# GNN attention and residual layer-norm kernel: regrouping the projection matmuls by PSUM bank, with changes to waits on the Pool and Vector engines

A Trainium2 kernel in raw Bass, reviewed for correctness before it was run.

## The reference

~~~python
import numpy as np
import jax
import jax.numpy as jnp
def _softmax(x, axis=-1):
    return jax.nn.softmax(x, axis=axis)
def _gelu(x):
    return jax.nn.gelu(x, approximate=True)
def _silu(x):
    return jax.nn.silu(x)
def _sigmoid(x):
    return jax.nn.sigmoid(x)
def _layernorm(x, axis=-1, eps=1e-05):
    m = jnp.mean(x, axis=axis, keepdims=True)
    v = jnp.var(x, axis=axis, keepdims=True)
    return (x - m) / jnp.sqrt(v + eps)
def _scatter_add(tgt, idx, src, axis=0):
    return tgt.at[idx].add(src)
def _segment_sum(src, seg, n):
    return jax.ops.segment_sum(src, seg, n)
kernel_name = 'mk_gnn_resnorm_d1_gnn_r64_d28176'
def setup_inputs(seed: int=0):
    np.random.seed(seed)
    _w = jnp.asarray
    def _rec_inputs():
        import jax
        import jax.numpy as jnp
        _gk = jax.random.key(seed)
        x = -0.000202 + 1 * jax.random.normal(jax.random.fold_in(_gk, 1), (100000, 64), jnp.float32)
        src = jax.random.randint(jax.random.fold_in(_gk, 2), (50000,), 0, 100000, jnp.int32)
        dst = jnp.minimum((100000 * jax.random.uniform(jax.random.fold_in(_gk, 3), (50000,)) ** 2.0).astype(jnp.int32), 99999)
        _o = jnp.argsort(dst, stable=True)
        src = src[_o]
        dst = dst[_o]
        edge_attr_16 = -5.3897e-05 + 0.999841 * jax.random.normal(jax.random.fold_in(_gk, 12), (50000, 16), jnp.float32)
        return (x, src, dst, edge_attr_16)
    x, src, dst, edge_attr_16 = _rec_inputs()
    def _L0_gnn_setup():
        import jax, jax.numpy as jnp
        import numpy as np
        N_NODES = 100000
        N_EDGES = 25000
        D_IN = 64
        D_OUT = 64
        D_EDGE = 16
        NEG_SLOPE = 0.01
        LN_EPS = 1e-05
        key = jax.random.key(seed)
        ks = jax.random.split(key, 8)
        x = jax.random.normal(ks[0], (N_NODES, D_IN), dtype=jnp.float32)
        edge_attr = jax.random.normal(ks[1], (N_EDGES, D_EDGE), dtype=jnp.float32)
        W1 = jax.random.normal(ks[2], (D_OUT, D_IN + D_EDGE), dtype=jnp.float32) * 0.1
        W2 = jax.random.normal(ks[3], (D_OUT, D_IN), dtype=jnp.float32) * 0.1
        att_l = jax.random.normal(ks[4], (D_OUT,), dtype=jnp.float32) * 0.1
        att_r = jax.random.normal(ks[5], (D_IN,), dtype=jnp.float32) * 0.1
        bias = jnp.zeros((D_OUT,), dtype=jnp.float32)
        ln_gamma = jnp.ones((D_OUT,), dtype=jnp.float32)
        ln_beta = jnp.zeros((D_OUT,), dtype=jnp.float32)
        src = jax.random.randint(ks[6], (N_EDGES,), 0, N_NODES)
        dst = jax.random.randint(ks[7], (N_EDGES,), 0, N_NODES)
        return {'x': x, 'edge_attr': edge_attr, 'W1': W1, 'W2': W2, 'att_l': att_l, 'att_r': att_r, 'bias': bias, 'ln_gamma': ln_gamma, 'ln_beta': ln_beta, 'src': src, 'dst': dst}
    _L0_gnn_all = _L0_gnn_setup()
    _L0_gnn_in = {k: v for k, v in _L0_gnn_all.items() if k in ('W1', 'W2', 'att_l', 'att_r', 'bias', 'ln_gamma', 'ln_beta')}
    del _L0_gnn_all
    return {'x': x, 'src': src, 'dst': dst, 'edge_attr_16': edge_attr_16, 'L0_gnn_W1': _L0_gnn_in['W1'], 'L0_gnn_W2': _L0_gnn_in['W2'], 'L0_gnn_att_l': _L0_gnn_in['att_l'], 'L0_gnn_att_r': _L0_gnn_in['att_r'], 'L0_gnn_bias': _L0_gnn_in['bias'], 'L0_gnn_ln_gamma': _L0_gnn_in['ln_gamma'], 'L0_gnn_ln_beta': _L0_gnn_in['ln_beta']}
def reference(x, src, dst, edge_attr_16, L0_gnn_W1, L0_gnn_W2, L0_gnn_att_l, L0_gnn_att_r, L0_gnn_bias, L0_gnn_ln_gamma, L0_gnn_ln_beta):
    import jax
    import jax.numpy as jnp
    def _L0_gnn_ref(x, edge_attr, W1, W2, att_l, att_r, bias, ln_gamma, ln_beta, src, dst):
        import jax, jax.numpy as jnp
        import numpy as np
        N_NODES = 100000
        N_EDGES = 25000
        D_IN = 64
        D_OUT = 64
        D_EDGE = 16
        NEG_SLOPE = 0.01
        LN_EPS = 1e-05
        N = x.shape[0]
        x_t = x @ W2.T
        ar = (x * att_r).sum(-1)
        er = ar[dst]
        f_srt = jnp.concatenate([x[src], edge_attr], axis=-1) @ W1.T
        el = (f_srt * att_l).sum(-1)
        e = jax.nn.leaky_relu(er + el, NEG_SLOPE)
        e_max = jax.ops.segment_max(e, dst, num_segments=N)
        ex = jnp.exp(e - e_max[dst])
        denom = jax.ops.segment_sum(ex, dst, num_segments=N)
        alpha = ex / denom[dst]
        m = x_t[src] * alpha[:, None]
        h = jax.ops.segment_sum(m, dst, num_segments=N)
        out = h + bias
        mu = out.mean(-1, keepdims=True)
        var = ((out - mu) ** 2).mean(-1, keepdims=True)
        out = (out - mu) * jax.lax.rsqrt(var + LN_EPS) * ln_gamma + ln_beta
        return out
    x = _layernorm(x + _L0_gnn_ref(x, edge_attr_16, L0_gnn_W1, L0_gnn_W2, L0_gnn_att_l, L0_gnn_att_r, L0_gnn_bias, L0_gnn_ln_gamma, L0_gnn_ln_beta, src, dst), axis=-1)
    return x
_drawn_inputs = setup_inputs
def setup_inputs(seed=0):
    import zlib
    import numpy as np
    out = dict(_drawn_inputs(seed))
    spreads = {'L0_gnn_bias': (0.0, 0.1), 'L0_gnn_ln_gamma': (1.0, 0.2), 'L0_gnn_ln_beta': (0.0, 0.1)}
    factors = {}
    for name, (base, spread) in spreads.items():
        noise = np.random.default_rng([zlib.crc32(name.encode()), seed]).standard_normal(out[name].shape)
        drawn = base * np.exp(spread * noise) if base else spread * noise
        out[name] = jnp.asarray(drawn.astype(out[name].dtype))
    for name, factor in factors.items():
        out[name] = (out[name] * factor).astype(out[name].dtype)
    return out
~~~

## The kernel before

This version failed with a data race:

~~~text
PsumBankConflict: PSUM bank conflict (core 0): PE WRITE(psX0) and the earlier PE WRITE(psX0) both use PSUM bank 4, partitions 0-31, and nothing orders them: the earlier instruction is PE instruction #12 and engine PE is only synchronized with PE instructions through #10. PSUM collision: two Tensor Engine matmuls from different row tiles (stationary operands at SBUF partitions 0 and 64, tiling mode 64x128) write the same PSUM bank quadrant (partitions 0-127 and 0-127) without ordering. The PE array runs different row tiles of one tiling mode concurrently; on trn2 this is NRT error 1004 (PSUM_COLLISION) at 4 or more fp32 columns per matmul and silently wrong sums at 1-2 columns. Order the two with a semaphore wait, or put them on different banks. (neuron-cc's scheduler fences such pairs, in a pass concourse does not run; Tile serializes the accesses to each PSUM bank.)
Prior Instruction I-648 :  PE Matmult out=[dt.float32@psX0_set:[[1024, 128], [1, 65]]] in=[dt.float32@wc_set:[[65, 64], [1, 65]], dt.float32@xsT0_set:[[896, 64], [1, 128]]] start_tensor_calc=False stop_tensor_calc=False tile_size=(64, 128) tile_position=(0, 0) 
Current Instruction I-649 :  PE Matmult out=[dt.float32@psX0_set+65:[[1024, 128], [1, 65]]] in=[dt.float32@wc_set+4160:[[65, 64], [1, 65]], dt.float32@xsT0_set+57344:[[896, 64], [1, 128]]] start_tensor_calc=False stop_tensor_calc=False tile_size=(64, 128) tile_position=(64, 0) 
~~~

~~~python
import concourse.bass as bass
from concourse import mybir
from contextlib import ExitStack
def gnn_resnorm(nc, x, src, dst, edge_attr, W1, W2, att_l, att_r, bias, gamma, beta, out):
    f32, i32 = mybir.dt.float32, mybir.dt.int32
    ALU, ACT, AX = mybir.AluOpType, mybir.ActivationFunctionType, mybir.AxisListType.X
    P = 128
    NODES, D = x.shape
    EDGES, DE = edge_attr.shape
    GC = 14
    GROUPS = 28
    COLS = GC * GROUPS
    FULLP = EDGES // COLS
    REST = EDGES - FULLP * COLS
    assert FULLP == P - 1 and 0 < REST <= COLS
    J = 28
    BLOCKS = GROUPS
    LASTN = NODES - (BLOCKS - 1) * P * J
    LJ = 32
    LP = LASTN // LJ
    assert LP * LJ == LASTN and LP <= P
    JM = max(J, LJ)
    H = GC // 2
    E1 = D + 1
    EPS, SLOPE = 1e-5, 0.01
    BIG = 1e30
    FD = 40
    FAR = 1 << 20
    spill = nc.dram_tensor("xdst_rows", (P, COLS * D), f32).ap()
    def dense(t, b, last):
        if last:
            return t[(BLOCKS - 1) * P * J:NODES, :].rearrange("(p j) f -> p j f", p=LP)
        return t[bass.ds(b * (P * J), P * J), :].rearrange("(p j) f -> p j f", p=P)
    def group(t, g, n=GC):
        return t[:, bass.ds(g * n, n)]
    ctx = ExitStack()
    with ctx:
        def sb(name, shape, dt=f32):
            return ctx.enter_context(nc.sbuf_tensor(name, shape, dt))
        def sem(name):
            return ctx.enter_context(nc.semaphore(name))
        def pair(name):
            return [sem(f"{name}{b}") for b in range(2)]
        ident = sb("ident", [P, P])
        ones = sb("ones", [P, P])
        eps = sb("eps", [P, 1])
        later = sb("later", [P, P])
        w1 = sb("w1", [D, D + DE])
        w2 = sb("w2", [D, 2 * D])
        w1d = sb("w1d", [D, 2 * D])
        centre = sb("centre", [D, D])
        al = sb("al", [D, 1])
        alrep = sb("alrep", [D, P])
        rows = sb("rows", [P, 4, D])
        arow, brow, grow, erow = (rows[:, k, :] for k in range(4))
        vrow = sb("vrow", [P, D + DE])
        wc = sb("wc", [P, E1])
        brep = sb("brep", [1, H, E1])
        crow = sb("crow", [P, D])
        sc = sb("sc", [P, 8])
        srci = sb("srci", [P, COLS], i32)
        dsti = sb("dsti", [P, COLS], i32)
        dstg = sb("dstg", [P, COLS], i32)
        nxti = sb("nxti", [P, 1], i32)
        dstf = sb("dstf", [P, COLS])
        nxtf = sb("nxtf", [P, 1])
        el = sb("el", [P, COLS])
        er = sb("er", [P, COLS])
        s0 = sb("s0", [P, COLS])
        s1 = sb("s1", [P, COLS])
        pen = sb("pen", [P, COLS + 1])
        same = sb("same", [P, COLS + 1])
        isfirst = sb("isfirst", [P, COLS])
        scat = sb("scat", [P, COLS], i32)
        xt = sb("xt", [P, COLS, E1])
        idx = [sb(f"idx{b}", [P, 2, GC], i32) for b in range(2)]
        xs = [sb(f"xs{b}", [P, GC, D]) for b in range(2)]
        xd = [sb(f"xd{b}", [P, GC, D]) for b in range(2)]
        xsT = [sb(f"xsT{b}", [P, H, P]) for b in range(2)]
        xin = [sb(f"xin{b}", [P, JM, D]) for b in range(2)]
        yb = [sb(f"yb{b}", [P, JM, D]) for b in range(2)]
        work = sb("work", [P, GC, D])
        sq = sb("sq", [P, JM, D])
        st = sb("st", [P, 4, JM])
        tails = sb("tails", [P, 4, P])
        cand = sb("cand", [P, 2, P])
        gmax = sb("gmax", [P, 4])
        reach = sb("reach", [P, P])
        carry = sb("carry", [P, E1])
        psT = [ctx.enter_context(nc.psum_tensor(f"psT{b}", [P, 2, 512], f32)) for b in range(2)]
        psX = [ctx.enter_context(nc.psum_tensor(f"psX{b}", [P, 2, 512], f32)) for b in range(2)]
        s_const = sem("s_const")
        s_pads = sem("s_pads")
        s_load = sem("s_load")
        s_edge = sem("s_edge")
        s_attr = sem("s_attr")
        s_alrep = sem("s_alrep")
        s_wps = sem("s_wps")
        s_wsb = sem("s_wsb")
        s_attru = sem("s_attru")
        s_idx = pair("s_idx")
        s_gs = pair("s_gs")
        s_gd = pair("s_gd")
        s_tr = pair("s_tr")
        s_tc = pair("s_tc")
        s_xm = pair("s_xm")
        s_xc = pair("s_xc")
        s_er = pair("s_er")
        s_sp = pair("s_sp")
        s_xin = pair("s_xin")
        s_xu = pair("s_xu")
        s_yc = pair("s_yc")
        s_sq = pair("s_sq")
        s_y = pair("s_y")
        s_st = pair("s_st")
        s_var = pair("s_var")
        s_dev = pair("s_dev")
        s_bv = sem("s_bv")
        s_bd = sem("s_bd")
        s_v = sem("s_v")
        s_e = sem("s_e")
        s_ex = sem("s_ex")
        s_tail = sem("s_tail")
        s_tps = sem("s_tps")
        s_mul = sem("s_mul")
        s_run = sem("s_run")
        s_cps = sem("s_cps")
        s_re = pair("s_re")
        s_a = pair("s_a")
        s_asq = pair("s_asq")
        s_b = pair("s_b")
        s_bsq = pair("s_bsq")
        s_av = pair("s_av")
        s_ad = pair("s_ad")
        s_bvar = pair("s_bvar")
        s_bdev = pair("s_bdev")
        s_z = pair("s_z")
        s_sc = pair("s_sc")
        attr = xt[:, :, :].rearrange("p c f -> p (c f)")[:, 0:COLS * DE].rearrange("p (c f) -> p c f", f=DE)
        block = ctx.enter_context(nc.Block())
        class Steps:
            base, n = 0, 0
            def __call__(self, ins):
                ins.then_inc(s_v, 1)
                self.n += 1
                nc.vector.wait_ge(s_v, self.base + self.n)
        def sums_of(b):
            return xin[b][:, 0:GC, :]
        def over(row, n, width=D):
            return row.unsqueeze(1).broadcast_to([row.shape[0], n, width])
        def along(cols, width=D):
            return cols.unsqueeze(2).broadcast_to([cols.shape[0], cols.shape[1], width])
        @block.sync
        def _(sp):
            sp.dma_start(w1[:, :], W1).then_inc(s_load, 16)
            for k in range(2):
                sp.dma_start(w2[:, k * D:(k + 1) * D], W2).then_inc(s_load, 16)
                sp.dma_start(w1d[:, k * D:(k + 1) * D], W1[:, 0:D]).then_inc(s_load, 16)
            with nc.allow_non_contiguous_dma(reason="one number for each partition"):
                sp.dma_start(al[:, :], att_l.unsqueeze(1)).then_inc(s_load, 16)
            for k, row in enumerate((att_r, bias, gamma, beta)):
                sp.dma_start(rows[:, k, :], row.unsqueeze(0).broadcast_to([P, D])).then_inc(s_load, 16)
            sp.wait_ge(s_pads, 1)
            for to, a in ((srci, src), (dstg, dst), (dsti, dst)):
                sp.dma_start(to[0:FULLP, :],
                             a[0:FULLP * COLS].rearrange("(p c) -> p c", p=FULLP)).then_inc(s_edge, 16)
                sp.dma_start(to[FULLP:P, 0:REST],
                             a[FULLP * COLS:EDGES].rearrange("(p c) -> p c", p=1)).then_inc(s_edge, 16)
            with nc.allow_non_contiguous_dma(reason="one number for each partition"):
                sp.dma_start(nxti[0:FULLP, :], dst.unsqueeze(1)[COLS:EDGES:COLS, :]).then_inc(s_edge, 16)
            sp.dma_start(attr[0:FULLP], edge_attr[0:FULLP * COLS, :].rearrange("(p c) f -> p c f", p=FULLP)
                         ).then_inc(s_attr, 16)
            sp.dma_start(attr[FULLP:P, 0:REST, :], edge_attr[FULLP * COLS:EDGES, :].rearrange("(p c) f -> p c f", p=1)
                         ).then_inc(s_attr, 16)
            for b in range(2):
                sp.dma_start(xin[b][:, 0:J, :], dense(x, b, False)).then_inc(s_xin[b], 16)
            def stores(i, last):
                for b in range(2):
                    g = i * 2 + b
                    end = last and b == 1
                    np_, nj = (LP, LJ) if end else (P, J)
                    if not last:
                        sp.wait_ge(s_xu[b], i + 1)
                        sp.dma_start(xin[b][:, 0:J, :], dense(x, g + 2, False)).then_inc(s_xin[b], 16)
                    sp.wait_ge(s_er[b], i + 1)
                    sp.dma_start(group(spill, g, GC * D), xd[b][:, :, :].rearrange("p c f -> p (c f)")
                                 ).then_inc(s_sp[b], 16)
                    sp.wait_ge(s_y[b], i + 1)
                    sp.dma_start(dense(out, g, end), yb[b][0:np_, 0:nj, :]).then_inc(s_st[b], 16)
            pairs = GROUPS // 2
            with sp.Fori(0, pairs - 2) as i:
                stores(i, False)
            i = pairs - 2
            for b in range(2):
                sp.wait_ge(s_xu[b], i + 1)
                np_, nj = (LP, LJ) if b else (P, J)
                sp.dma_start(xin[b][0:np_, 0:nj, :], dense(x, 2 * i + b + 2, b == 1)).then_inc(s_xin[b], 16)
                sp.wait_ge(s_er[b], i + 1)
                sp.dma_start(group(spill, 2 * i + b, GC * D), xd[b][:, :, :].rearrange("p c f -> p (c f)")
                             ).then_inc(s_sp[b], 16)
                sp.wait_ge(s_y[b], i + 1)
                sp.dma_start(dense(out, 2 * i + b, False), yb[b][:, 0:J, :]).then_inc(s_st[b], 16)
            stores(pairs - 1, True)
            for b in range(2):
                sp.wait_ge(s_sp[b], 16 * pairs)
            for b in range(2):
                sp.dma_start(xd[b][:, :, :].rearrange("p c f -> p (c f)"), group(spill, b, GC * D)
                             ).then_inc(s_re[b], 16)
            with sp.Fori(0, pairs - 1) as i:
                for b in range(2):
                    sp.wait_ge(s_b[b], i + 1)
                    sp.dma_start(xd[b][:, :, :].rearrange("p c f -> p (c f)"), group(spill, i * 2 + b + 2, GC * D)
                                 ).then_inc(s_re[b], 16)
            for b in range(2):
                sp.wait_ge(s_st[b], 16 * pairs)
        @block.gpsimd
        def _(pool):
            nc.gpsimd.memset(srci[:, :], 0)
            nc.gpsimd.memset(dstg[:, :], 0)
            nc.gpsimd.memset(dsti[:, :], FAR)
            nc.gpsimd.memset(attr, 0.0)
            nc.gpsimd.memset(nxti[:, :], 2 * FAR).then_inc(s_pads, 1)
            nc.gpsimd.memset(ident[:, :], 0.0)
            nc.gpsimd.memset(ones[:, :], 1.0)
            nc.gpsimd.memset(eps[:, :], EPS)
            nc.gpsimd.memset(centre[:, :], -1.0 / D).then_inc(s_const, 1)
            pool.wait_ge(s_const, 1)
            nc.gpsimd.affine_select(out=ident[:, :], in_=ident[:, :], compare_op=ALU.not_equal, fill=1.0,
                                    base=0, pattern=[[1, P]], channel_multiplier=-1)
            nc.gpsimd.affine_select(out=later[:, :], in_=ones[:, :], compare_op=ALU.is_gt, fill=0.0,
                                    base=0, pattern=[[1, P]], channel_multiplier=-1)
            nc.gpsimd.affine_select(out=centre[:, :], in_=centre[:, :], compare_op=ALU.not_equal, fill=1.0 - 1.0 / D,
                                    base=0, pattern=[[1, D]], channel_multiplier=-1).then_inc(s_const, 1)
            def gathers(i):
                for b in range(2):
                    pool.wait_ge(s_idx[b], i + 1)
                    pool.wait_ge(s_tr[b], i)
                    pool.wait_ge(s_const, 1)
                    for k in range(GC):
                        nc.gpsimd.indirect_dma_start(xs[b][:, k, :], None, x[:, :], bass.IndirectOffsetOnAxis(
                            ap=idx[b][:, 0, k:k + 1], axis=0)).then_inc(s_gs[b], 16)
                    pool.wait_ge(s_sp[b], i * 16)
                    pool.wait_ge(s_const, 1)
                    for k in range(GC):
                        nc.gpsimd.indirect_dma_start(xd[b][:, k, :], None, x[:, :], bass.IndirectOffsetOnAxis(
                            ap=idx[b][:, 1, k:k + 1], axis=0)).then_inc(s_gd[b], 16)
            with pool.Fori(0, GROUPS // 2) as i:
                gathers(i)
            pool.wait_ge(s_ex, 1)
            nc.gpsimd.tensor_tensor(xt[:, :, FD:D], xt[:, :, FD:D], along(xt[:, :, D], D - FD), ALU.mult
                                    ).then_inc(s_mul, 1)
            for b in range(2):
                pool.wait_ge(s_st[b], 16 * (GROUPS // 2))
            with pool.Fori(0, GROUPS // 2) as i:
                for b in range(2):
                    pool.wait_ge(s_z[b], i + 1)
                    pool.wait_ge(s_const, 1)
                    for k in range(GC):
                        nc.gpsimd.indirect_dma_start(out[:, :], bass.IndirectOffsetOnAxis(
                            ap=idx[b][:, 0, k:k + 1], axis=0), yb[b][:, k, :], None,
                            bounds_check=NODES - 1, oob_is_err=False).then_inc(s_sc[b], 16)
            for b in range(2):
                pool.wait_ge(s_sc[b], 16 * GC * (GROUPS // 2))
        @block.scalar
        def _(act):
            def deviation(total):
                return nc.scalar.activation(total, total, ACT.Sqrt, scale=1.0 / D, bias=eps[0:total.shape[0], :])
            act.wait_ge(s_const, 1)
            act.wait_ge(s_bv, 1)
            deviation(sc[:, 1:2]).then_inc(s_bd, 1)
            def part(i, last):
                for b in range(2):
                    np_, nj = (LP, LJ) if last and b == 1 else (P, J)
                    act.wait_ge(s_tr[b], i + 1)
                    act.wait_ge(s_xm[b], i)
                    nc.scalar.copy(xsT[b][:, 0:4, :].rearrange("p k e -> p (k e)"), psT[b][:, 0, :])
                    nc.scalar.copy(xsT[b][:, 4:H, :].rearrange("p k e -> p (k e)"), psT[b][:, 1, 0:(H - 4) * P]
                                   ).then_inc(s_tc[b], 1)
                    act.wait_ge(s_yc[b], i + 1)
                    nc.scalar.activation(sq[0:np_, 0:nj, :], yb[b][0:np_, 0:nj, :], ACT.Square).then_inc(s_sq[b], 1)
                    act.wait_ge(s_var[b], i + 1)
                    deviation(st[0:np_, 1, 0:nj]).then_inc(s_dev[b], 1)
                    act.wait_ge(s_xm[b], i + 1)
                    for h in range(2):
                        last_copy = nc.scalar.copy(
                            xt[:, bass.ds(i * (2 * GC) + (b * GC + h * H), H), :].rearrange("p c f -> p (c f)"),
                            psX[b][:, h, 0:H * E1])
                    last_copy.then_inc(s_xc[b], 1)
            act.wait_ge(s_attru, 1)
            with act.Fori(0, GROUPS // 2 - 1) as i:
                part(i, False)
            part(GROUPS // 2 - 1, True)
            act.wait_ge(s_e, 1)
            nc.scalar.activation(xt[:, :, D], s0[:, :], ACT.Exp).then_inc(s_ex, 1)
            with act.Fori(0, GROUPS // 2) as i:
                for b in range(2):
                    act.wait_ge(s_a[b], i + 1)
                    nc.scalar.activation(sq[:, 0:GC, :], sums_of(b), ACT.Square).then_inc(s_asq[b], 1)
                    act.wait_ge(s_av[b], i + 1)
                    deviation(st[:, 1, 0:GC]).then_inc(s_ad[b], 1)
                    act.wait_ge(s_b[b], i + 1)
                    nc.scalar.activation(sq[:, 0:GC, :], yb[b][:, 0:GC, :], ACT.Square).then_inc(s_bsq[b], 1)
                    act.wait_ge(s_bvar[b], i + 1)
                    deviation(st[:, 3, 0:GC]).then_inc(s_bdev[b], 1)
        @block.tensor
        def _(pe):
            pe.wait_ge(s_load, 16 * 10)
            pe.wait_ge(s_alrep, 1)
            nc.tensor.matmul(psT[0][:, 0, 0:D + DE], alrep[:, :], w1[:, :], start=True, stop=True)
            nc.tensor.matmul(psT[0][:, 1, 0:D], w2[:, :], centre[:, :], start=True, stop=True)
            nc.tensor.matmul(psT[1][:, 0, 0:1], w1d[:, :], al[:, :], start=True, stop=True).then_inc(s_wps, 1)
            pe.wait_ge(s_wsb, 1)
            with pe.Fori(0, GROUPS // 2) as i:
                for b in range(2):
                    pe.wait_ge(s_gs[b], i * (16 * GC) + 16 * GC)
                    pe.wait_ge(s_tc[b], i)
                    for k in range(H):
                        last = nc.tensor.transpose(psT[b][:, k // 4, (k % 4) * P:(k % 4 + 1) * P],
                                                   xs[b][:, 2 * k:2 * k + 2, :].rearrange("p c f -> p (c f)"),
                                                   ident[:, :])
                    last.then_inc(s_tr[b], 1)
                    pe.wait_ge(s_tc[b], i + 1)
                    pe.wait_ge(s_xc[b], i)
                    for h in range(2):
                        nc.tensor.matmul(psX[b][:, h, 0:H * E1], ones[0:1, :],
                                         brep[0:1, :, :].rearrange("p c f -> p (c f)"), start=True, stop=False)
                        for m in range(H):
                            k, half = divmod(h * H + m, 2)
                            last = nc.tensor.matmul(psX[b][:, h, m * E1:(m + 1) * E1],
                                                    xsT[b][D * half:D * (half + 1), k, :],
                                                    wc[D * half:D * (half + 1), :], start=False, stop=(m == H - 1))
                    last.then_inc(s_xm[b], 1)
            pe.wait_ge(s_tail, 1)
            for b in range(2):
                pe.wait_ge(s_tc[b], GROUPS // 2)
            nc.tensor.matmul(psT[0][:, 0, :], ones[:, :], tails[:, :, :].rearrange("p k q -> p (k q)"),
                             start=True, stop=True).then_inc(s_tps, 1)
            pe.wait_ge(s_run, 1)
            nc.tensor.matmul(psX[0][:, 0, 0:E1], reach[:, :], xt[:, COLS - 1, :], start=True, stop=True
                             ).then_inc(s_cps, 1)
        @block.vector
        def _(dve):
            V = nc.vector
            step = Steps()
            def done(ins, s, count):
                ins.then_inc(s, 1)
                dve.wait_ge(s, count)
            def copy_idx(g, b):
                V.tensor_copy(idx[b][:, 0, :], group(srci, g))
                V.tensor_copy(idx[b][:, 1, :], group(dstg, g)).then_inc(s_idx[b], 1)
            dve.wait_ge(s_edge, 16 * 7)
            for b in range(2):
                copy_idx(b, b)
            dve.wait_ge(s_load, 16 * 10)
            dve.wait_ge(s_const, 2)
            V.tensor_copy(alrep[:, :], al[:, 0:1].broadcast_to([D, P])).then_inc(s_alrep, 1)
            step(V.tensor_reduce(sc[:, 0:1], brow, AX, ALU.add))
            step(V.tensor_scalar(sc[:, 0:1], sc[:, 0:1], 1.0 / D, None, ALU.mult))
            step(V.tensor_scalar(brow, brow, sc[:, 0:1], None, ALU.subtract))
            step(V.tensor_tensor(crow[:, :], brow, brow, ALU.mult))
            V.tensor_reduce(sc[:, 1:2], crow[:, :], AX, ALU.add).then_inc(s_bv, 1)
            dve.wait_ge(s_bd, 1)
            step(V.reciprocal(sc[:, 2:3], sc[:, 1:2]))
            step(V.tensor_scalar(crow[:, :], brow, sc[:, 2:3], None, ALU.mult))
            step(V.tensor_tensor(crow[:, :], crow[:, :], grow, ALU.mult))
            step(V.tensor_tensor(crow[:, :], crow[:, :], erow, ALU.add))
            step(V.memset(brep[:, :, :], 0.0))
            step(V.tensor_copy(brep[:, :, 0:D], over(brow[0:1, :], H)))
            dve.wait_ge(s_wps, 1)
            step(V.tensor_copy(vrow[:, :], psT[0][:, 0, 0:D + DE]))
            step(V.tensor_copy(wc[:, 0:D], psT[0][:, 1, 0:D]))
            done(V.tensor_copy(wc[:, D:E1], psT[1][:, 0, 0:1]), s_wsb, 1)
            dve.wait_ge(s_attr, 32)
            step(V.tensor_tensor(attr, attr, over(vrow[:, D:D + DE], COLS, DE), ALU.mult))
            done(V.tensor_reduce(el[:, :], attr, AX, ALU.add), s_attru, 1)
            def part(i, last):
                for b in range(2):
                    g = i * 2 + b
                    np_, nj = (LP, LJ) if last and b == 1 else (P, J)
                    y, q, t = yb[b][0:np_, 0:nj, :], sq[0:np_, 0:nj, :], st[0:np_, :, 0:nj]
                    dve.wait_ge(s_xin[b], i * 16 + 16)
                    dve.wait_ge(s_st[b], i * 16)
                    done(V.tensor_tensor(y, xin[b][0:np_, 0:nj, :], over(crow[0:np_, :], nj), ALU.add), s_xu[b], i + 1)
                    step(V.tensor_reduce(t[:, 0, :], y, AX, ALU.add))
                    step(V.tensor_scalar(t[:, 0, :], t[:, 0, :], 1.0 / D, None, ALU.mult))
                    done(V.tensor_tensor(y, y, along(t[:, 0, :]), ALU.subtract), s_yc[b], i + 1)
                    dve.wait_ge(s_gs[b], i * (16 * GC) + 16 * GC)
                    dve.wait_ge(s_gd[b], i * (16 * GC) + 16 * GC)
                    if not last:
                        copy_idx(g + 2, b)
                    step(V.tensor_tensor(work[:, :, :], xd[b][:, :, :], over(arow, GC), ALU.mult))
                    dve.wait_ge(s_sq[b], i + 1)
                    V.tensor_reduce(t[:, 1, :], q, AX, ALU.add).then_inc(s_var[b], 1)
                    step(V.tensor_reduce(group(er, g), work[:, :, :], AX, ALU.add))
                    V.tensor_tensor(xd[b][:, :, :], xd[b][:, :, :], over(erow, GC), ALU.add).then_inc(s_er[b], 1)
                    dve.wait_ge(s_dev[b], i + 1)
                    step(V.reciprocal(t[:, 1, :], t[:, 1, :]))
                    V.tensor_tensor(y, y, along(t[:, 1, :]), ALU.mult).then_inc(s_y[b], 1)
            def repeat(count, body):
                start = step.n
                with dve.Fori(0, count) as i:
                    step.base, step.n = i * PER[body.__name__] + start, 0
                    body(i)
                    assert step.n == PER[body.__name__], (body.__name__, step.n)
                step.base, step.n = 0, start + count * PER[body.__name__]
            PER = {"dense_and_er": 2 * 5, "rows_out": 2 * 14}
            def dense_and_er(i):
                part(i, False)
            repeat(GROUPS // 2 - 1, dense_and_er)
            part(GROUPS // 2 - 1, True)
            dfirst, dlast = dstf[:, 0:1], dstf[:, COLS - 1:COLS]
            V.tensor_copy(nxtf[:, :], nxti[:, :])
            V.memset(same[:, 0:1], 0.0)
            step(V.tensor_copy(dstf[:, :], dsti[:, :]))
            V.tensor_tensor(same[:, 1:COLS], dstf[:, 1:COLS], dstf[:, 0:COLS - 1], ALU.is_equal)
            step(V.tensor_tensor(same[:, COLS:COLS + 1], dlast, nxtf[:, :], ALU.is_equal))
            V.tensor_scalar(pen[:, :], same[:, :], 1.0, BIG, ALU.subtract, ALU.mult)
            V.tensor_scalar(isfirst[:, :], dstf[:, :], dfirst, None, ALU.is_equal)
            step(V.scalar_tensor_tensor(s1[:, :], same[:, 1:COLS + 1], float(FAR), dstf[:, :], ALU.mult, ALU.add))
            V.tensor_copy(scat[:, :], s1[:, :])
            for b in range(2):
                dve.wait_ge(s_xc[b], GROUPS // 2)
            step(V.tensor_tensor(el[:, :], el[:, :], xt[:, :, D], ALU.add))
            step(V.tensor_tensor(er[:, :], er[:, :], el[:, :], ALU.add))
            step(V.scalar_tensor_tensor(er[:, :], er[:, :], SLOPE, er[:, :], ALU.mult, ALU.max))
            step(V.tensor_tensor_scan(s0[:, :], pen[:, 0:COLS], er[:, :], -BIG, ALU.add, ALU.max))
            step(V.tensor_tensor_scan(el[:, ::-1], pen[:, COLS:0:-1], s0[:, ::-1], -BIG, ALU.add, ALU.max))
            for k, end in enumerate((dlast, dfirst, s0[:, COLS - 1:COLS], el[:, 0:1])):
                ins = V.tensor_scalar(tails[:, k, :], ident[:, :], end, None, ALU.mult)
            ins.then_inc(s_tail, 1)
            dve.wait_ge(s_tps, 1)
            ends = psT[0][:, 0, :].rearrange("p (k q) -> p k q", q=P)
            for k, end in enumerate((dfirst, dlast)):
                step(V.tensor_scalar(cand[:, :, :], ends[:, 0:2, :], end, -BIG, ALU.not_equal, ALU.mult))
                step(V.tensor_tensor(cand[:, :, :], cand[:, :, :], ends[:, 2:4, :], ALU.add))
                step(V.tensor_reduce(gmax[:, k:k + 1], cand[:, :, :].rearrange("p k q -> p (k q)"), AX, ALU.max))
                step(V.tensor_scalar(s0[:, :], dstf[:, :], end, -BIG, ALU.not_equal, ALU.mult))
                step(V.scalar_tensor_tensor(el[:, :], s0[:, :], gmax[:, k:k + 1], el[:, :], ALU.add, ALU.max))
            V.tensor_tensor(s0[:, :], er[:, :], el[:, :], ALU.subtract).then_inc(s_e, 1)
            step(V.scalar_tensor_tensor(reach[:, :], ends[:, 1, :], dlast, later[:, :], ALU.is_equal, ALU.mult))
            dve.wait_ge(s_ex, 1)
            step(V.tensor_tensor(xt[:, :, 0:FD], xt[:, :, 0:FD], along(xt[:, :, D], FD), ALU.mult))
            for f in (*range(FD), D):
                V.tensor_tensor_scan(xt[:, :, f], same[:, 0:COLS], xt[:, :, f], 0.0, ALU.mult, ALU.add)
            dve.wait_ge(s_mul, 1)
            for f in range(FD, D):
                ins = V.tensor_tensor_scan(xt[:, :, f], same[:, 0:COLS], xt[:, :, f], 0.0, ALU.mult, ALU.add)
            done(ins, s_run, 1)
            dve.wait_ge(s_cps, 1)
            step(V.tensor_copy(carry[:, :], psX[0][:, 0, 0:E1]))
            def rows_out(i):
                for b in range(2):
                    g = i * 2 + b
                    a = sums_of(b)
                    y, q = yb[b][:, 0:GC, :], sq[:, 0:GC, :]
                    den, rs, mu, dv = (st[:, k, 0:GC] for k in range(4))
                    first = group(isfirst, g)
                    sums = xt[:, bass.ds(g * GC, GC), :]
                    step(V.tensor_tensor(work[:, :, :], along(first), over(carry[:, 0:D], GC), ALU.mult))
                    V.tensor_tensor(a, sums[:, :, 0:D], work[:, :, :], ALU.add).then_inc(s_a[b], 1)
                    step(V.scalar_tensor_tensor(den, first, carry[:, D:E1], sums[:, :, D], ALU.mult, ALU.add))
                    step(V.tensor_scalar(den, den, 1e-30, None, ALU.max))
                    step(V.reciprocal(den, den))
                    dve.wait_ge(s_asq[b], i + 1)
                    step(V.tensor_reduce(rs, q, AX, ALU.add))
                    step(V.tensor_tensor(rs, rs, den, ALU.mult))
                    V.tensor_tensor(rs, rs, den, ALU.mult).then_inc(s_av[b], 1)
                    dve.wait_ge(s_ad[b], i + 1)
                    step(V.reciprocal(rs, rs))
                    step(V.tensor_tensor(rs, rs, den, ALU.mult))
                    dve.wait_ge(s_sc[b], i * (16 * GC))
                    V.tensor_copy(idx[b][:, 0, :], group(scat, g))
                    step(V.tensor_tensor(y, a, along(rs), ALU.mult))
                    step(V.tensor_tensor(y, y, over(grow, GC), ALU.mult))
                    dve.wait_ge(s_re[b], i * 16 + 16)
                    step(V.tensor_tensor(y, y, xd[b][:, :, :], ALU.add))
                    step(V.tensor_reduce(mu, y, AX, ALU.add))
                    step(V.tensor_scalar(mu, mu, 1.0 / D, None, ALU.mult))
                    done(V.tensor_tensor(y, y, along(mu), ALU.subtract), s_b[b], i + 1)
                    dve.wait_ge(s_bsq[b], i + 1)
                    V.tensor_reduce(dv, q, AX, ALU.add).then_inc(s_bvar[b], 1)
                    dve.wait_ge(s_bdev[b], i + 1)
                    step(V.reciprocal(dv, dv))
                    V.tensor_tensor(y, y, along(dv), ALU.mult).then_inc(s_z[b], 1)
            repeat(GROUPS // 2, rows_out)
def kernel(**inputs):
    import numpy as _np
    import concourse.bacc as _bacc
    from concourse import mybir as _mybir
    from concourse.bass_utils import run_bass_kernel_spmd as _run
    nc = _bacc.Bacc("TRN2", target_bir_lowering=False, num_devices=1)
    arrays, args = {}, []
    for name in ("x", "src", "dst", "edge_attr_16", "L0_gnn_W1", "L0_gnn_W2", "L0_gnn_att_l", "L0_gnn_att_r",
                 "L0_gnn_bias", "L0_gnn_ln_gamma", "L0_gnn_ln_beta"):
        a = _np.ascontiguousarray(inputs[name])
        arrays[f"in_{name}_dram"] = a
        args.append(nc.dram_tensor(f"in_{name}_dram", a.shape, _mybir.dt.from_np(a.dtype), kind="ExternalInput").ap())
    args.append(nc.dram_tensor("out_0_dram", (100000, 64), _mybir.dt.float32, kind="ExternalOutput").ap())
    gnn_resnorm(nc, *args)
    r = _run(nc, [arrays], core_ids=[0])
    return r.results[0]["out_0_dram"]
~~~

## The change

The change gives each of the two PSUM banks of `psX[b]` its own half of the PE rows. Bank 0 takes the even edge columns from partitions 0-63 and bank 1 the odd columns from partitions 64-127, so no bank is written by two row tiles. The bias seed becomes a 64-row product with `brow / D` replicated on every partition, and ScalarE puts even and odd columns back in place with a strided copy. The Pool loops take their wait thresholds from registers computed once per trip. The scan of the weight column moves behind Pool's multiply, and the second phase waits for the dense stores before it reuses `yb`.

~~~diff
--- before.py
+++ after.py
@@ -54,9 +54,9 @@
         rows = sb("rows", [P, 4, D])
         arow, brow, grow, erow = (rows[:, k, :] for k in range(4))
         vrow = sb("vrow", [P, D + DE])
         wc = sb("wc", [P, E1])
-        brep = sb("brep", [1, H, E1])
+        brep = sb("brep", [P, H, E1])
         crow = sb("crow", [P, D])
         sc = sb("sc", [P, 8])
         srci = sb("srci", [P, COLS], i32)
         dsti = sb("dsti", [P, COLS], i32)
@@ -231,17 +231,18 @@
                                     base=0, pattern=[[1, P]], channel_multiplier=-1)
             nc.gpsimd.affine_select(out=centre[:, :], in_=centre[:, :], compare_op=ALU.not_equal, fill=1.0 - 1.0 / D,
                                     base=0, pattern=[[1, D]], channel_multiplier=-1).then_inc(s_const, 1)
             def gathers(i):
-                for b in range(2):
-                    pool.wait_ge(s_idx[b], i + 1)
+                after, spilled = pool.to_reg(i + 1), pool.to_reg(i * 16)
+                for b in range(2):
+                    pool.wait_ge(s_const, 1)
+                    pool.wait_ge(s_idx[b], after)
                     pool.wait_ge(s_tr[b], i)
-                    pool.wait_ge(s_const, 1)
                     for k in range(GC):
                         nc.gpsimd.indirect_dma_start(xs[b][:, k, :], None, x[:, :], bass.IndirectOffsetOnAxis(
                             ap=idx[b][:, 0, k:k + 1], axis=0)).then_inc(s_gs[b], 16)
-                    pool.wait_ge(s_sp[b], i * 16)
                     pool.wait_ge(s_const, 1)
+                    pool.wait_ge(s_sp[b], spilled)
                     for k in range(GC):
                         nc.gpsimd.indirect_dma_start(xd[b][:, k, :], None, x[:, :], bass.IndirectOffsetOnAxis(
                             ap=idx[b][:, 1, k:k + 1], axis=0)).then_inc(s_gd[b], 16)
             with pool.Fori(0, GROUPS // 2) as i:
@@ -251,11 +252,12 @@
                                     ).then_inc(s_mul, 1)
             for b in range(2):
                 pool.wait_ge(s_st[b], 16 * (GROUPS // 2))
             with pool.Fori(0, GROUPS // 2) as i:
-                for b in range(2):
-                    pool.wait_ge(s_z[b], i + 1)
+                after = pool.to_reg(i + 1)
+                for b in range(2):
                     pool.wait_ge(s_const, 1)
+                    pool.wait_ge(s_z[b], after)
                     for k in range(GC):
                         nc.gpsimd.indirect_dma_start(out[:, :], bass.IndirectOffsetOnAxis(
                             ap=idx[b][:, 0, k:k + 1], axis=0), yb[b][:, k, :], None,
                             bounds_check=NODES - 1, oob_is_err=False).then_inc(s_sc[b], 16)
@@ -282,10 +284,10 @@
                     deviation(st[0:np_, 1, 0:nj]).then_inc(s_dev[b], 1)
                     act.wait_ge(s_xm[b], i + 1)
                     for h in range(2):
                         last_copy = nc.scalar.copy(
-                            xt[:, bass.ds(i * (2 * GC) + (b * GC + h * H), H), :].rearrange("p c f -> p (c f)"),
-                            psX[b][:, h, 0:H * E1])
+                            xt[:, bass.ds(i * (2 * GC) + b * GC, GC), :].rearrange("p (k h) f -> p k h f", h=2)[:, :, h, :],
+                            psX[b][:, h, 0:H * E1].rearrange("p (k f) -> p k f", f=E1))
                     last_copy.then_inc(s_xc[b], 1)
             act.wait_ge(s_attru, 1)
             with act.Fori(0, GROUPS // 2 - 1) as i:
                 part(i, False)
@@ -321,15 +323,14 @@
                     last.then_inc(s_tr[b], 1)
                     pe.wait_ge(s_tc[b], i + 1)
                     pe.wait_ge(s_xc[b], i)
                     for h in range(2):
-                        nc.tensor.matmul(psX[b][:, h, 0:H * E1], ones[0:1, :],
-                                         brep[0:1, :, :].rearrange("p c f -> p (c f)"), start=True, stop=False)
-                        for m in range(H):
-                            k, half = divmod(h * H + m, 2)
-                            last = nc.tensor.matmul(psX[b][:, h, m * E1:(m + 1) * E1],
-                                                    xsT[b][D * half:D * (half + 1), k, :],
-                                                    wc[D * half:D * (half + 1), :], start=False, stop=(m == H - 1))
+                        half = slice(D * h, D * (h + 1))
+                        nc.tensor.matmul(psX[b][:, h, 0:H * E1], ones[half, :],
+                                         brep[half, :, :].rearrange("p c f -> p (c f)"), start=True, stop=False)
+                        for k in range(H):
+                            last = nc.tensor.matmul(psX[b][:, h, k * E1:(k + 1) * E1], xsT[b][half, k, :],
+                                                    wc[half, :], start=False, stop=(k == H - 1))
                     last.then_inc(s_xm[b], 1)
             pe.wait_ge(s_tail, 1)
             for b in range(2):
                 pe.wait_ge(s_tc[b], GROUPS // 2)
@@ -364,9 +365,9 @@
             step(V.tensor_scalar(crow[:, :], brow, sc[:, 2:3], None, ALU.mult))
             step(V.tensor_tensor(crow[:, :], crow[:, :], grow, ALU.mult))
             step(V.tensor_tensor(crow[:, :], crow[:, :], erow, ALU.add))
             step(V.memset(brep[:, :, :], 0.0))
-            step(V.tensor_copy(brep[:, :, 0:D], over(brow[0:1, :], H)))
+            step(V.tensor_scalar(brep[:, :, 0:D], over(brow, H), 1.0 / D, None, ALU.mult))
             dve.wait_ge(s_wps, 1)
             step(V.tensor_copy(vrow[:, :], psT[0][:, 0, 0:D + DE]))
             step(V.tensor_copy(wc[:, 0:D], psT[0][:, 1, 0:D]))
             done(V.tensor_copy(wc[:, D:E1], psT[1][:, 0, 0:1]), s_wsb, 1)
@@ -439,16 +440,18 @@
             V.tensor_tensor(s0[:, :], er[:, :], el[:, :], ALU.subtract).then_inc(s_e, 1)
             step(V.scalar_tensor_tensor(reach[:, :], ends[:, 1, :], dlast, later[:, :], ALU.is_equal, ALU.mult))
             dve.wait_ge(s_ex, 1)
             step(V.tensor_tensor(xt[:, :, 0:FD], xt[:, :, 0:FD], along(xt[:, :, D], FD), ALU.mult))
-            for f in (*range(FD), D):
+            for f in range(FD):
                 V.tensor_tensor_scan(xt[:, :, f], same[:, 0:COLS], xt[:, :, f], 0.0, ALU.mult, ALU.add)
             dve.wait_ge(s_mul, 1)
-            for f in range(FD, D):
+            for f in range(FD, E1):
                 ins = V.tensor_tensor_scan(xt[:, :, f], same[:, 0:COLS], xt[:, :, f], 0.0, ALU.mult, ALU.add)
             done(ins, s_run, 1)
             dve.wait_ge(s_cps, 1)
             step(V.tensor_copy(carry[:, :], psX[0][:, 0, 0:E1]))
+            for b in range(2):
+                dve.wait_ge(s_st[b], 16 * (GROUPS // 2))
             def rows_out(i):
                 for b in range(2):
                     g = i * 2 + b
                     a = sums_of(b)
~~~

## The check

The check is the build for the chip, then a run in the instruction-level simulator with its race detector on. The run must end, and the outputs must be finite and agree with the reference within bounds. The ways it can end:

A. it passes
B. a data race: two accesses to the same memory (SBUF, PSUM or DRAM) that nothing orders, a PSUM bank conflict among them
C. a semaphore race: a wait that different increments can meet, or an increment or clear that is not ordered with a wait and can change what the wait sees
D. deadlock or hang: instructions wait on each other for ever, whether the build finds the cycle, the simulator stops, or the run times out
E. NaN or inf turns up in an output or on the way
F. wrong values: finite, but they differ from the reference by more than the check allows
G. a read of memory that was never written or still holds another tile's data, or an access out of bounds
H. the build refuses the kernel: no space, an operand or instruction that the hardware rules do not allow, or a check of the builder such as low-precision accumulation
I. the chip stops the program with an error

## The review, before the run

**PSUM row tiles (the old fault).** For bank `h`, the seed `ones[half, :]` x `brep[half, :, :]` and all seven `xsT[b][half, k, :]` products use the same `half`. Bank 0 therefore sees only row tile 0, and bank 1 only row tile 64, in every trip. The two tiles may overlap in time, but on different banks.
- The full-height `reach` matmul into `psX[0]` comes after `pe.wait_ge(s_run, 1)`. DVE reaches that point only after `s_xc[b] >= 14`.
- The set-up matmuls all use row tile 0, and `s_wsb` separates them from the transposes.

**Accumulation.** `start=True` clears the bank's `has_written` bits, and the seed writes all 7*65 = 455 columns, which is at most 512. Each later matmul adds within those columns. The seed is 64 * (brow/64) = brow, and column D is zero from the memset. `brep` is written on 128 partitions and stepped before `s_wsb`.

**Layout.** Transpose `k` puts column 2k on partitions 0-63 and column 2k+1 on 64-127. Bank `h`, slot `k` is therefore column 2k+h. The copy target `"p (k h) f -> p k h f"` with `[:, :, h, :]` is the same column. Shapes are [128, 7, 65] on both sides.

**psT, xsT, psX reuse.** `s_tr`, `s_tc`, `s_xm` and `s_xc` each rise once per trip. PE waits `s_tc >= i`, then `i + 1`, and `s_xc >= i`. ACT waits `s_xm >= i` before it rewrites `xsT`. Safe.

**Gathers.** The `xs` gathers wait for `s_tr >= i`, and the `xd` gathers wait for `s_sp >= 16i`. `idx[b]` is rewritten only after `s_gs` and `s_gd` reach 224(i+1). Later increments on these semaphores cannot be issued before the wait is met, so no wait is ambiguous.

**Dense phase.** `xin`, `yb` and `s_st` form a closed chain. The 12 loop trips, the trip written out at i = 12 and the last one give 14 stores per buffer. The final block is 101 x 32 = 3232 rows, as `LASTN` requires. `sq` and `st` are shared by both `b`, but ACT's next write always follows a later DVE increment.

**Second phase.** Pool reads `xt[:, :, D]` during its multiply. The in-place scan of that column now runs after `dve.wait_ge(s_mul, 1)`, which closes a write-after-read hazard. The new `s_st >= 224` waits keep `rows_out` from overwriting `yb` under the last dense stores. Pool also waits for them before scattering into `out`. The `spill` reads follow `s_sp >= 224`, and `s_re` counts 1 + 13 = 14 loads.

**Step counts.** `dense_and_er` makes 5 steps per half and `rows_out` makes 14, matching `PER`.

**Numerics.** Forward and backward max scans, `gmax` over partition ends and the `reach` carry handle runs that cross partitions. Pad destinations FAR and 2*FAR stay exact in fp32. Padded and non-final rows get indices above `NODES - 1` and are dropped. BIG = 1e30 doubles without overflow. Every SBUF column read has been written.

**Space.** About 194 KiB per partition is used. `brep` already reserved its bytes on all partitions, so the enlargement costs nothing. All eight PSUM banks are used.

**Least trust.** The Pool loops deserve the least.
- A register-valued wait (`s_tr[b], i`, `s_sp[b], spilled`, `s_z[b], after`) now stands directly before `indirect_dma_start`. Before, a constant wait stood there. The `to_reg` calls are emitted inside the loop bodies, so their values should be fresh each trip.
- Fourteen scatters into `out[:, :]` are in flight together. Their live rows are distinct, because only the last edge of a run keeps an in-range index. That is safe if addresses are judged by actual row.
- Pool and DVE multiply interleaved but disjoint columns of `xt` (40:64 against 0:40) at the same time. That is safe at byte granularity.

No line shows an actual overlap or a missing wait.

A 64%, B 14%, C 3%, D 3%, E 1%, F 4%, G 2%, H 8%, I 1%
Forecast: A

## The result

The version passed the check.

## Why

**PSUM banks of `psX`.** The earlier run decides the main point. It stopped on two products with stationary operands at partitions 0 and 64, at offsets 0 and 65 of one bank of `psX0`, with no wait between them.

The count places that pair early. Three set-up matmuls and seven transposes make ten PE instructions, the seed is the eleventh, and products `m = 0` and `m = 1` follow. The first is #12 in the message, which falls in the first trip.

The new code fixes the row tile per bank with `half = slice(D * h, D * (h + 1))`. The seed `ones[half, :]` and all seven `xsT[b][half, k, :]` use it. Two row tiles may still overlap, but on different banks, which is one of the two remedies the message names. The Trainium skill, "PSUM — Partial Sum Buffer", describes the same collision between row tiles.

Between trips, `pe.wait_ge(s_xc[b], i)` orders the next seed after ScalarE's reads. If the halves had been mixed within a bank again, with no wait between them, the earlier fault would have been expected to return (not run).

**Seed value.** The seed now sums 64 rows, so `brep` holds `brow` times `1.0 / D`. Dividing by 64 only changes the exponent for these values. With a plain copy of `brow` on all partitions, the seed would have been 64 times `brow`, the centred bias (not run).

**Edge order.** Bank `h`, slot `k` holds edge column 2k+h. The target `"p (k h) f -> p k h f"` with `[:, :, h, :]` undoes that. The old contiguous target would have put columns 0, 2, ..., 12 into the first seven places, giving wrong values (not run).

**Weight column of `xt`.** Pool reads `xt[:, :, D]` in its multiply. The scan that overwrites that column now sits in `for f in range(FD, E1)`, after `dve.wait_ge(s_mul, 1)`. Before the change it ran ahead of that wait, and nothing ordered it with Pool's read.

**`yb` between the phases.** The last dense store of each buffer is the fourteenth. The last dense part waits only for 13 x 16 on `s_st[b]`. In `rows_out`, the first write of `y` precedes the wait on `s_re[b]`, and `s_sc[b] >= 0` holds at once. The new `dve.wait_ge(s_st[b], 16 * (GROUPS // 2))`, with 14 x 16 = 224, covers that store.

**What is not settled.** The earlier run stopped in the first trip, so it never judged the second phase. Whether the weight-column scan or the missing `s_st` waits would have been reported is not run.

No run isolates the `to_reg` thresholds or the new order of Pool's waits. The pass shows only that they are compatible with this check. It also shows that the fourteen scatters into `out[:, :]` with no wait between them were not reported, but not by which rule the detector judged them. The code makes their live rows distinct, because `dst` arrives sorted and `scat` adds `FAR` to every edge but the last of a run.

## On a chip

The softmax and both norms use ScalarE's `Exp` and `Sqrt`, and the Trainium skill, "ScalarE: Activation LUTs", reports measured errors of up to 165 ULP for exp and 58 for sqrt over [1,2). Nothing shown says whether the simulator models those tables, so the margin to the bounds on a chip stays open.

## The review in hindsight

The forecast was right. The deciding step was the first one: "For bank `h`, the seed `ones[half, :]` x `brep[half, :, :]` and all seven `xsT[b][half, k, :]` products use the same `half`." It was followed through to the permuted copy target, the factor 1/64 in the seed and the full-height `reach` matmul. The review also found the two hazards outside the reported line, the scan of column D and the last dense stores.

There are two real gaps. The review never mentions that `attr` is a view into the bytes of `xt`. ScalarE's first copies into `xt` are ordered after the last read of `attr` by `act.wait_ge(s_attru, 1)`, since DVE raises `s_attru` with that read, and again by `act.wait_ge(s_yc[b], i + 1)`, since DVE raises `s_yc` later. The other gap is "Every SBUF column read has been written", which closes a whole class of faults without quoting a line. The pad memsets behind `s_pads` and the full-range copies into `xt` would have supported it.

Of the register thresholds it said that the `to_reg` calls are emitted inside the loop body, so that their values "should be fresh each trip". That was an expectation, and it was fairly listed under least trust.

## What to carry to other kernels

When matmuls of half height share a PSUM bank quadrant, check that every write to it in their tiling mode, a seed of that mode included, comes from one row tile, or that a wait or an explicit drain separates the tiles. Regrouping outputs by bank can change their order and the contraction length of a seed, so follow both through to the copy out and to the scale. A run that stops at its first conflict says nothing of later phases; there, check reused buffers against the count of the last transfer, not the one before it.
